# A change to a kernel

A Trainium2 kernel in raw Bass. Each change is traced through the code before it is run; then its result is given, and at the end why.

## The inputs

From the reference program:

~~~python
kernel_name = 'mk_cond_seq_d4_seqx_r4_9128f4'
~~~

The reference program's inputs, by name, type and shape:

~~~text
x: float32 [64, 64, 256]
cond_1024: float32 [64, 256]
fside_BxSx3_0: float32 [64, 64, 3]
L0_cond_W_mod: float32 [256, 1536]
L0_cond_b_mod: float32 [1536]
L0_cond_W_qkv: float32 [256, 3072]
L0_cond_W_out: float32 [1024, 256]
L0_cond_b_out: float32 [256]
L0_cond_W1: float32 [256, 1024]
L0_cond_b1: float32 [1024]
L0_cond_W2: float32 [1024, 256]
L0_cond_b2: float32 [256]
L1_cond_norm1_w: float32 [256]
L1_cond_qkv_w: float32 [768, 256]
L1_cond_q_norm_w: float32 [16]
L1_cond_k_norm_w: float32 [16]
L1_cond_proj_w: float32 [256, 256]
L1_cond_proj_b: float32 [256]
L1_cond_norm2_w: float32 [256]
L1_cond_w1: float32 [682, 256]
L1_cond_w3: float32 [682, 256]
L1_cond_w2: float32 [256, 682]
L1_cond_ada_w: float32 [1536, 256]
L1_cond_ada_b: float32 [1536]
L2_cond_in_proj_w: float32 [768, 256]
L2_cond_in_proj_b: float32 [768]
L2_cond_out_w: float32 [256, 256]
L2_cond_out_b: float32 [256]
L2_cond_mlp_w1: float32 [1024, 256]
L2_cond_mlp_b1: float32 [1024]
L2_cond_mlp_w2: float32 [256, 1024]
L2_cond_mlp_b2: float32 [256]
L2_cond_film_w: float32 [1536, 256]
L2_cond_film_b: float32 [1536]
L2_cond_tg_fc_w: float32 [1024, 256]
L2_cond_tg_fc_b: float32 [1024]
L2_cond_tg_out_w: float32 [256, 512]
L2_cond_tg_out_b: float32 [256]
L3_cond_ln_g: float32 [256]
L3_cond_ln_b: float32 [256]
L3_cond_W1: float32 [256, 256]
L3_cond_b1: float32 [256]
L3_cond_W2: float32 [256, 8192]
L3_cond_b2: float32 [8192]
~~~

## The kernel

This version passes the check below. Parts that the changes do not touch are left out, as marked.

~~~python
import numpy as np
import concourse.bass as bass
from concourse import mybir
from contextlib import ExitStack
F32 = mybir.dt.float32
F32R = mybir.dt.float32r
ACT = mybir.ActivationFunctionType
ALU = mybir.AluOpType
AXX = mybir.AxisListType.X
LN_EXP = "natural_log_exp_and_others"
P = 128
B, T, D = 64, 64, 256
N = B * T
DH = D // P
CH = 512
NCH = N // CH
CB = CH // T
# ... lines 18 to 30 left out
class Count:
    def __init__(self, handle):
        self.h, self.base = handle, CREDIT
    def at(self, n):
        return n + self.base
    def passed(self, n):
        self.base += n
def cond_stack_kernel(nc, io):
    ctx = ExitStack()
    with ctx:
# ... lines 41 to 50 left out
        MOD = [sb(f"MOD{l}", [P, 6, DH, B]) for l in range(3)]
# ... lines 52 to 63 left out
        f_xs, f_xh, f_xl, f_mean, f_d, f_dd, f_ss, f_sqh, f_sql, f_var, f_v, f_ln, f_rs = [
            count(n) for n in ("f_xs", "f_xh", "f_xl", "f_mean", "f_d", "f_dd", "f_ss", "f_sqh", "f_sql", "f_var", "f_v", "f_ln", "f_rs")]
        f_n1, f_n2, f_n3, f_n, f_m, f_h, f_hh, f_hl, h_done = [
            count(n) for n in ("f_n1", "f_n2", "f_n3", "f_n", "f_m", "f_h", "f_hh", "f_hl", "h_done")]
# ... lines 68 to 73 left out
        q_sb, ka_sb, kd_sb, va_sb, vd_sb = [count(n) for n in ("q_sb", "ka_sb", "kd_sb", "va_sb", "vd_sb")]
# ... lines 75 to 101 left out
        with ExitStack() as sc:
# ... lines 103 to 125 left out
            with nc.Block() as block:
                small = [(cT[:], io["condT"].rearrange("(k p) b -> p k b", p=P)), (bm[:], io["b_mods"]), (n12[:], io["norm_w"]),
                         (ident[:], io["ident"]), (hmask[:], io["hmask"]), (pos[:], io["pos"]),
                         (ada[:], io["cond"]), (bias_cols[:], io["bias_cols"]), (tgb[:], io["tg_b"]),
                         (gB[:], io["ln_gb"].rearrange("(o a) d -> o a d", o=1).to_broadcast([B, 2, D])),
                         (b1[:], io["l3_b1"]), (b2c[:], io["l3_b2c"]),
                         (b2r[:], io["l3_b2r"].rearrange("(o a) n -> o a n", o=1).to_broadcast([B, 2, D * RANK])),
# ... lines 133 to 228 left out
                def _(dve):
# ... lines 230 to 233 left out
                    step(nc.vector.tensor_reduce(st[:, 0:1], ada[:], AXX, ALU.add))
# ... lines 235 to 237 left out
                    step(nc.vector.tensor_reduce(st[:, 1:2], ada[:], AXX, ALU.add))
                    nc.vector.tensor_scalar(st[:, 2:3], st[:, 1:2], 1.0 / D, 1e-5, ALU.mult, ALU.add).then_inc(s_max.h, 1)
# ... lines 240 to 242 left out
                    step(nc.vector.tensor_scalar(an2[:], an, float(np.float32(1 / (2 * np.pi))), 12582912.0, ALU.mult, ALU.add))
                    step(nc.vector.tensor_scalar(an2[:], an2[:], 12582912.0, None, ALU.subtract))
                    for part in io["two_pi"]:
                        step(nc.vector.scalar_tensor_tensor(out=an.rearrange("p t a -> p (t a)"), in0=an2[:].rearrange("p t a -> p (t a)"),
                                                            scalar=-part, in1=an.rearrange("p t a -> p (t a)"), op0=ALU.mult, op1=ALU.add))
# ... lines 248 to 251 left out
                    nc.vector.tensor_scalar(an3[:], an3[:], -1.0, float(np.float32(np.pi / 2)), ALU.mult, ALU.add).then_inc(qk_n.h, 1)
                    for l in range(3):
                        for h in range(2):
                            u = l * 2 + h
                            dve.wait_ge(q_ps.h, q_ps.at(u + 1))
                            nc.vector.tensor_tensor(
                                MOD[l][:, 3 * h:3 * h + 3].rearrange("p a k b -> p (a k) b"),
                                bk[u % 2][:, 0:6 * B].rearrange("p (m b) -> p m b", b=B),
                                bm[:, l, 6 * h:6 * h + 6].unsqueeze(2).to_broadcast([P, 6, B]), ALU.add).then_inc(k_ps.h, 1)
                            dve.wait_ge(k_ps.h, k_ps.at(u + 1))
                            i = SC_A if h == 0 else SC_M
                            if l == 1:
                                for k in range(DH):
                                    step(nc.vector.tensor_scalar(MOD[l][:, i, k], MOD[l][:, i, k], 1.0, n12[:, h, k:k + 1], ALU.add, ALU.mult))
                            else:
                                step(nc.vector.tensor_scalar(MOD[l][:, i], MOD[l][:, i], 1.0, None, ALU.add))
# ... lines 268 to 270 left out
                    nc.vector.tensor_tensor(ada2[:], ada[:], gB[:, 1], ALU.add).then_inc(s_sub.h, 1)
                    for q in range(2):
                        for h in range(DH):
                            u = q * 2 + h
                            dve.wait_ge(a_ps.h, a_ps.at(u + 1))
                            nc.vector.tensor_tensor(
                                As[:, q, h].rearrange("p b r -> p r b"), BK[u % 2][:].rearrange("p (r b) -> p r b", b=B),
                                b2c[:, q, h].unsqueeze(2).to_broadcast([P, RANK, B]), ALU.add).then_inc(g_act.h, 1)
                    for q in range(2):
                        for n in range(4):
                            u = q * 4 + n
                            dve.wait_ge(s_ready.h, s_ready.at(u + 1))
                            nc.vector.tensor_tensor(Bs[:, q, n * 512:(n + 1) * 512], S2[0:B, u % 2, :],
                                                    b2r[:, q, n * 512:(n + 1) * 512], ALU.add).then_inc(g_hi.h, 1)
                    step_v.pending = step.n[0]
            d_in.passed(16 * n_small); w_in.passed(96); w_hi.passed(64); w_lo.passed(64)
            q_ps.passed(6); t4_ps.passed(1); o_ps.passed(1); a_ps.passed(4); s_ready.passed(8)
            q_sb.passed(1); p_exp.passed(1); step_a.passed(4); pt_sb.passed(1); o_sb.passed(1)
            step_v.passed(step_v.pending); ka_sb.passed(1); s_max.passed(1); qk_n.passed(1); k_ps.passed(6)
            s_sub.passed(1); g_act.passed(4); g_hi.passed(8); out_dma.passed(64)
        def tok(c):
            return bass.ds(c * CH, CH)
        def load_split(sp_list, scope):
# ... lines 294 to 309 left out
            def passed():
                w_st[0].passed(16 * ((n + 1) // 2)); w_st[1].passed(16 * (n // 2)); w_hi.passed(n); w_lo.passed(n)
            return sync, scalar, vector, n, passed
        class Front:
            def __init__(self, scope, l, i_sh, i_sc, centred, eps, mean_bank, var_bank, free_mean, free_var, h_free, keep_h=True, preload=False):
                tag = f"{nc.next_id()}"
                self.preload = preload
                self.l, self.i_sh, self.i_sc, self.centred, self.eps = l, i_sh, i_sc, centred, eps
                self.mean_bank, self.var_bank, self.free_mean, self.free_var, self.h_free = mean_bank, var_bank, free_mean, free_var, h_free
# ... lines 319 to 322 left out
                self.Tm = sb("Tm" + tag, [P, DH, CH], F32, scope)
                self.V1, self.V2, self.V3 = [sb(f"V{i}" + tag, [P, CH], F32, scope) for i in range(3)]
                self.H32 = [sb(f"H32_{i}" + tag, [P, DH, CH], F32, scope) for i in range(2 if keep_h else 1)]
                self.HH = [sb(f"HH_{i}" + tag, [P, DH, CH], F32R, scope) for i in range(2)]
                self.HL = [sb(f"HL_{i}" + tag, [P, DH, CH], F32R, scope) for i in range(2)]
            def h32(self, p):
                return self.H32[p % len(self.H32)]
            def _by_batch(self, i):
                return MOD[self.l][:, i]
# ... lines 332 to 335 left out
            def act_square(self, act, c):
                act.wait_ge(f_h.h, f_h.at(c))
                if self.centred:
                    act.wait_ge(f_d.h, f_d.at(c + 1))
                nc.scalar.activation(self.Tm[:], self.Dv[:] if self.centred else X[:, :, tok(c)], ACT.Square).then_inc(f_dd.h, 1)
# ... lines 341 to 344 left out
            def act_rstd(self, act, c):
                if self.preload:
                    nc.scalar.preload_act_table_set(LN_EXP)
                act.wait_ge(f_v.h, f_v.at(c + 1))
                nc.scalar.activation(self.V2[:], self.V1[:], ACT.Ln).then_inc(f_ln.h, 1)
                act.wait_ge(f_ln.h, f_ln.at(c + 1))
                nc.scalar.activation(self.V2[:], self.V2[:], ACT.Exp, scale=-0.5).then_inc(f_rs.h, 1)
            def act_hh(self, act, c, p):
                act.wait_ge(f_h.h, f_h.at(c + 1))
                nc.scalar.activation(self.HH[p][:], self.h32(p)[:], ACT.Copy).then_inc(f_hh.h, 1)
            def pool_xs(self, pool, c):
                pool.wait_ge(f_sql.h, f_sql.at(c))
                nc.gpsimd.tensor_tensor(self.XS[:], X[:, 0, tok(c)], X[:, 1, tok(c)], ALU.add).then_inc(f_xs.h, 1)
            def pool_xl(self, pool, c):
                pool.wait_ge(f_xh.h, f_xh.at(c + 1))
                nc.gpsimd.tensor_tensor(self.FB[:], self.XS[:], self.FA[:].bitcast(F32), ALU.subtract).then_inc(f_xl.h, 1)
            def pool_ss(self, pool, c):
                pool.wait_ge(f_dd.h, f_dd.at(c + 1))
                if not self.centred:
                    pool.wait_ge(f_sql.h, f_sql.at(c))
                nc.gpsimd.tensor_tensor(self.XS[:], self.Tm[:, 0], self.Tm[:, 1], ALU.add).then_inc(f_ss.h, 1)
# ... lines 366 to 378 stand in the diff
            def pe_mean(self, pe, c):
                if self.centred:
                    pe.wait_ge(f_xl.h, f_xl.at(c + 1))
                    self.free_mean(pe, c)
                    self._sum(self.mean_bank).then_inc(f_mean.h, 1)
            def pe_var(self, pe, c):
                pe.wait_ge(f_sql.h, f_sql.at(c + 1))
                self.free_var(pe, c)
                self._sum(self.var_bank).then_inc(f_var.h, 1)
# ... lines 388 to 394 stand in the diff
                dve.wait_ge(f_var.h, f_var.at(c + 1))
                nc.vector.tensor_scalar(self.V1[:], self.var_bank, self.eps, None, ALU.add).then_inc(f_v.h, 1)
            def dve_norm(self, dve, c):
                dve.wait_ge(f_rs.h, f_rs.at(c + 1))
                nc.vector.scalar_tensor_tensor(out=self.V3[:], in0=self.V2[:], scalar=-0.5, in1=self.V2[:], op0=ALU.mult, op1=ALU.mult).then_inc(f_n1.h, 1)
                dve.wait_ge(f_n1.h, f_n1.at(c + 1))
                nc.vector.tensor_tensor(self.V3[:], self.V3[:], self.V1[:], ALU.mult).then_inc(f_n2.h, 1)
                dve.wait_ge(f_n2.h, f_n2.at(c + 1))
                nc.vector.scalar_tensor_tensor(out=self.V3[:], in0=self.V3[:], scalar=1.5, in1=self.V2[:], op0=ALU.add, op1=ALU.mult).then_inc(f_n3.h, 1)
                dve.wait_ge(f_n3.h, f_n3.at(c + 1))
                r = self.V3[:].unsqueeze(1).to_broadcast([P, DH, CH])
# ... lines 406 to 422 stand in the diff
            def act_all(self, act, c, p, early=False):
                if self.centred:
                    self.act_xh(act, c)
                self.act_square(act, c)
                self.act_sqh(act, c)
                if not early:
                    self.act_rstd(act, c)
                    self.act_hh(act, c, p)
            def pool_all(self, pool, c, early=False):
                if self.centred:
                    self.pool_xs(pool, c)
                    self.pool_xl(pool, c)
# ... lines 435 to 455 stand in the diff
                body(2 * j + 1, 1, 2)
            body(NCH - 2, 0, 1)
            body(NCH - 1, 1, 0)
        def split3(out, w_hi_ap, w_lo_ap, x_hi, x_lo, first, last):
            nc.tensor.matmul(out, w_lo_ap, x_hi, start=first, stop=False)
# ... lines 461 to 466 left out
        def residual_half(c, l, m, i_g, bcol, RT, bank):
            nc.vector.scalar_tensor_tensor(
                out=RT[:, m].rearrange("p (b t) -> p b t", t=T), in0=bank[:, m].rearrange("p (b t) -> p b t", t=T),
                scalar=bias_cols[:, bcol + m:bcol + m + 1],
                in1=MOD[l][:, i_g, m, bass.ds(c * CB, CB)].unsqueeze(2).to_broadcast([P, CB, T]),
                op0=ALU.add, op1=ALU.mult).then_inc(out_taken.h, 1)
        def residual_pool(pool, c, RT):
            pool.wait_ge(out_taken.h, out_taken.at(2 * c + 2))
            nc.gpsimd.tensor_tensor(spare[:, 0:1], RT[:, 0, 0:1], RT[:, 1, 0:1], ALU.add).then_inc(spare_done.h, 1)
            pool.wait_ge(spare_done.h, spare_done.at(1))
            nc.gpsimd.tensor_tensor(X[:, :, tok(c)], X[:, :, tok(c)], RT[:], ALU.add).then_inc(x_added.h, 1)
        def attention0():
            with ExitStack() as sc:
# ... lines 480 to 487 left out
                KB = [sb(f"KB0_{i}", [P, CB, 2, T], scope=sc) for i in range(2)]
                VB = [sb(f"VB0_{i}", [P, CB, 2, 2, DH0], scope=sc) for i in range(2)]
# ... lines 490 to 500 left out
                def pe_proj(pe, G, jj, c, p, first):
                    if jj == 0:
                        pe.wait_ge(f_hl.h, f_hl.at(c + 1))
# ... lines 504 to 520 left out
                def pe_v(pe, G, jj, c, p):
                    for hf in range(2):
# ... lines 523 to 526 left out
                        for b in range(CB // 2):
                            for k in range(DH):
                                for h2 in range(2):
                                    bb = hf * CB // 2 + b
                                    last = nc.tensor.matmul(BK[hf][h2 * T:(h2 + 1) * T, b * P:(b + 1) * P],
                                                            fr.h32(p)[:, k, bb * T:(bb + 1) * T], WV[:, k, h2, jj:jj + 2, :],
# ... lines 533 to 555 left out
                def dve_v(dve, jj, c):
                    if jj % 2 == 0:
                        gr = c * 4 + jj // 2
                        for hf in range(2):
                            dve.wait_ge(v_ps.h, v_ps.at(2 * gr + hf + 1))
                            if not (isinstance(gr, int) and gr < 2):
# ... lines 562 to 568 stand in the diff
                    def body(c, p, more):
                        for j in range(2, PAIRS):
                            step(c, j, p, more)
                        for j in range(2):
                            step(c + 1, j, 1 - p, more, tail=True)
# ... lines 574 to 577 left out
                with nc.Block() as block:
# ... lines 579 to 584 left out
                    def _(pe):
                        for c in range(2):
# ... lines 587 to 590 left out
                            fr.pe_var(pe, c)
# ... lines 592 to 595 left out
                        def step(c, j, p, more, tail=False, first=False):
# ... lines 597 to 649 left out
                            if more == 2 and not first:
                                if j == M_MEAN:
                                    fr.pe_mean(pe, c + 2)
                                if j == M_VAR:
                                    fr.pe_var(pe, c + 1)
# ... lines 655 to 658 left out
                    def _(act):
# ... lines 660 to 666 left out
                        def step(c, j, p, more, tail=False, first=False):
# ... lines 668 to 685 left out
                            if more and not tail and not first and j == M_NORM:
                                fr.act_rstd(act, c + 1)
                            if more and not tail and j == M_HH:
                                fr.act_hh(act, c + 1, 1 - p)
# ... lines 690 to 700 left out
                    def _(dve):
                        fr.dve_all(dve, 0, 0)
                        fr.dve_all(dve, 1, 1, early=True)
                        fr.dve_v(dve, 1)
# ... lines 705 to 707 left out
                        dve_v(dve, 0, 0)
                        def step(c, j, p, more, tail=False, first=False):
                            g = c * PAIRS + j
                            if more or not tail:
# ... lines 712 to 716 left out
                                nc.vector.tensor_tensor(SP[j % 2][:].rearrange("p t a k -> p (t a) k"), sv,
                                                        mx[:, j % 2].unsqueeze(2).to_broadcast([P, TL * 2, T]), ALU.subtract).then_inc(s_sub.h, 1)
                            weights = (more or not tail or j == 0) and not (first and j == 0)
                            if weights:
                                i = (j + 1) % 2
                                dve.wait_ge(p_exp.h, p_exp.at(g))
                                nc.vector.tensor_reduce(sm[:, i], SP[i][:].rearrange("p t a k -> p (t a) k"), AXX, ALU.add).then_inc(p_sum.h, 1)
                                dve.wait_ge(p_sum.h, p_sum.at(g))
                                nc.vector.reciprocal(rs[:, i], sm[:, i]).then_inc(p_rec.h, 1)
# ... lines 726 to 733 stand in the diff
                                dve_proj(dve, g + 1, jn, cn)
                            if weights:
                                dve.wait_ge(o_ps.h, o_ps.at(g))
                                dve.wait_ge(p_rec.h, p_rec.at(g))
                                dve.wait_ge(ot_ps.h, ot_ps.at(g - 1))
                                nc.vector.tensor_tensor(OT[:], O.rearrange("p (a d) -> p a d", d=DH0),
                                                        rs[:, i].unsqueeze(2).to_broadcast([P, TL * 2, DH0]), ALU.mult).then_inc(o_sb.h, 1)
                            if ahead:
                                dve_v(dve, jn, cn)
                            if more and not tail and not first and j == M_NORM:
                                fr.dve_norm(dve, c + 1)
                            if more and not tail and j == M_HL:
                                fr.dve_hl(dve, c + 1, 1 - p)
                            if more == 2 and not first:
                                if not tail and j == M_D - 1:
                                    fr.dve_d(dve, c + 2)
                                if tail and j == M_VAR:
                                    fr.dve_v(dve, c + 1)
# ... lines 752 to 758 left out
                    def _(pool):
                        for i in range(2):
                            nc.gpsimd.memset(KB[i][:], 0.0).then_inc(step_p.h, 1)
                            nc.gpsimd.memset(VB[i][:], 0.0).then_inc(step_p.h, 1)
                        fr.pool_all(pool, 0)
                        fr.pool_all(pool, 1, early=True)
                        def body(c, p, more):
# ... lines 766 to 772 stand in the diff
                                fr.pool_sql(pool, c + 2)
                            residual_pool(pool, c, RT)
                        chunks(pool, body)
                fr.passed(); l_passed(); d_in.passed(16); step_p.passed(4)
                n = NCH * PAIRS
                for c in (q_ps, k_ps, q_sb, ka_sb, kd_sb, s_ready, s_max, s_sub, p_exp, p_sum, p_rec, pt_ps, pt_sb, o_ps, o_sb,
                          ot_ps, ot_hi, ot_lo, out_ready, v_ps, va_sb, vd_sb):
                    c.passed(n)
                out_taken.passed(2 * NCH); x_added.passed(NCH)
        def feed_forward(tag, l, kind, n_m, ins1, in2, centred, eps, bcol_in, bcol_out):
            with ExitStack() as sc:
# ... lines 784 to 787 left out
                h_free = lambda e, c: None if isinstance(c, int) and c < 2 else e.wait_ge(a_ps.h, a_ps.at(n_m * (c - 1)))
                MB, VBK = S2[:, 0, :], S2[:, 1, :]
                fr = Front(sc, l, SH_M, SC_M, centred, eps, MB, VBK,
                           lambda pe, c: pe.wait_ge(f_d.h, f_d.at(c)), lambda pe, c: pe.wait_ge(f_v.h, f_v.at(c)), h_free, keep_h=False, preload=True)
# ... lines 792 to 808 left out
                def h_x(eng, c, p):
                    if eng is nc.scalar:
                        if not (isinstance(c, int) and c < 2):
                            h_free(eng, c)
                        nc.scalar.activation(fr.HH[p][:], X[:, :, tok(c)], ACT.Copy).then_inc(f_hh.h, 1)
                    else:
# ... lines 815 to 824 stand in the diff
                    @block.sync
                    def _(sp):
                        l_sync(sp)
                    @block.tensor
                    def _(pe):
                        def up(G, m, c, p, first):
                            if m == 0:
                                pe.wait_ge(f_hl.h, f_hl.at(c + 1))
# ... lines 833 to 841 left out
                        if not gate:
                            for c in range(2):
                                fr.pe_mean(pe, c)
                                fr.pe_var(pe, c)
                        pe.wait_ge(w_lo.h, w_lo.at(n_w))
                        up(0, 0, 0, 0, True)
                        def body(c, p, more):
                            for m in range(n_m):
# ... lines 850 to 863 left out
                                if more == 2 and not gate and m == M_SQL:
                                    fr.pe_var(pe, c + 2)
                        chunks(pe, body)
                    @block.scalar
                    def _(act):
# ... lines 869 to 874 left out
                        def body(c, p, more):
                            for m in range(n_m):
# ... lines 877 to 893 left out
                                if more and m == M_RSTD:
                                    fr.act_rstd(act, c + 1)
                                if more and m == M_HH:
                                    fr.act_hh(act, c + 1, 1 - p)
# ... lines 898 to 906 left out
                    def _(dve):
# ... lines 908 to 913 left out
                        def body(c, p, more):
                            for m in range(n_m):
                                g = c * n_m + m
                                gf = Gf[m % 2][:]
                                if not gate and more and m == M_VAR:
                                    fr.dve_v(dve, c + 1)
# ... lines 920 to 933 left out
                                dve.wait_ge(g_hi.h, g_hi.at(g + 1))
                                nc.vector.tensor_tensor(Gl[m % 2][:], gf, Gh[m % 2][:].bitcast(F32), ALU.subtract).then_inc(g_lo.h, 1)
                                if gate:
                                    if more and m == 0:
                                        h_x(dve, c + 1, 1 - p)
# ... lines 939 to 946 stand in the diff
                                    fr.dve_d(dve, c + 2)
                            dve.wait_ge(g_used.h, g_used.at((c + 1) * n_m))
                            if gate:
                                for mo in range(DH):
                                    nc.vector.scalar_tensor_tensor(out=X[:, mo, tok(c)], in0=O2[:, mo, :], scalar=bias_cols[:, bcol_out + mo:bcol_out + mo + 1],
                                                                   in1=X[:, mo, tok(c)], op0=ALU.add, op1=ALU.add).then_inc(out_taken.h, 1)
# ... lines 953 to 956 left out
                    def _(pool):
                        if not gate:
                            fr.pool_all(pool, 0)
                            fr.pool_all(pool, 1, early=True)
                        def body(c, p, more):
# ... lines 962 to 968 stand in the diff
                                fr.pool_ss(pool, c + 2)
                                fr.pool_sql(pool, c + 2)
                            residual_pool(pool, c, RT)
                        if not gate:
                            chunks(pool, body)
                if gate:
                    f_hh.passed(NCH); f_hl.passed(NCH)
                else:
                    fr.passed(); x_added.passed(NCH)
                l_passed()
                n = NCH * n_m
                for c in (a_ps, g_hi, g_lo, g_used):
                    c.passed(n)
                g_act.passed(2 * n if gate else n)
                if kind != "gelu":
                    g_mul.passed(n)
                out_taken.passed(2 * NCH)
        def attention12(l):
            with ExitStack() as sc:
# ... lines 988 to 1021 left out
                def pe_proj(pe, tt, t, c, p, first):
                    if t == 0:
                        pe.wait_ge(f_hl.h, f_hl.at(c + 1))
# ... lines 1025 to 1031 left out
                def pe_v(pe, tt, t, c, p, first):
                    if not first:
                        pe.wait_ge(va_sb.h, va_sb.at(tt)); pe.wait_ge(vd_sb.h, vd_sb.at(tt))
                    for b in range(2):
                        for k in range(DH):
                            for h2 in range(2):
                                last = nc.tensor.matmul(VBK[h2 * T:(h2 + 1) * T, b * P:(b + 1) * P],
                                                        fr.h32(p)[:, k, t * P + b * T:t * P + (b + 1) * T], WV[:, k, h2],
# ... lines 1040 to 1060 left out
                def dve_v(dve, tt, t):
                    dve.wait_ge(v_ps.h, v_ps.at(tt + 1))
                    if not (isinstance(tt, int) and tt < 2):
                        dve.wait_ge(o_ps.h, o_ps.at(tt - 3))
                    if l == 2:
                        for half in range(2):
                            nc.vector.tensor_tensor(VB[t][half * T:(half + 1) * T, :, :, half, 0:DH1], v_src(half),
                                                    VBI[half * T:(half + 1) * T].unsqueeze(1).to_broadcast([T, 2, PAIRS, DH1]),
                                                    ALU.add).then_inc((va_sb, vd_sb)[half].h, 1)
                    else:
                        nc.vector.tensor_copy(VB[t][T:P, :, :, 1, 0:DH1], v_src(1)).then_inc(vd_sb.h, 1)
                def dve_sum(dve, tt):
                    if l == 1:
                        dve.wait_ge(sq_sb.h, sq_sb.at(tt + 1))
                        nc.vector.tensor_reduce(SS[:, 0], SQ[:], AXX, ALU.add).then_inc(ss_sum.h, 1)
                        dve.wait_ge(ss_sum.h, ss_sum.at(tt + 1))
                        nc.vector.tensor_scalar(SS[:, 0], SS[:, 0], 1.0 / DH1, 1e-6, ALU.mult, ALU.add).then_inc(ss_eps.h, 1)
                def dve_qk(dve, tt, t):
                    qk = QKB[:].rearrange("p (h d) -> p h d", d=DH1)
                    if l == 1:
# ... lines 1081 to 1085 left out
                        nc.vector.scalar_tensor_tensor(out=SS[:, 3], in0=SS[:, 2], scalar=1.5, in1=SS[:, 1], op0=ALU.add, op1=ALU.mult).then_inc(ss_r.h, 1)
# ... lines 1087 to 1091 left out
                    if l == 1:
                        nc.vector.tensor_tensor(QN[t % 2][:], qk, SS[:, 3].unsqueeze(2).to_broadcast([P, 2 * H, DH1]), ALU.mult).then_inc(qk_n.h, 1)
                    else:
                        nc.vector.tensor_tensor(QN[t % 2][:], qk, WN[:], ALU.add).then_inc(qk_n.h, 1)
                def pool_rope(pool, tt, t):
                    pool.wait_ge(qk_n.h, qk_n.at(tt + 1))
                    q = QN[t % 2]
                    if l == 1:
# ... lines 1100 to 1102 left out
                        cs = rope_c1[:, bass.ds(tt, 1), :].to_broadcast([P, 2 * H, n])
                        sn = rope_s1[:, bass.ds(tt, 1), :].rearrange("p o (a i) -> p o a i", i=2)
                        qv = q[:, :, 0:n].rearrange("p h (a i) -> p h a i", i=2)
                        bv = RB[:, :, 0:n].rearrange("p h (a i) -> p h a i", i=2)
                        halves = [(bv[:, :, :, i], qv[:, :, :, 1 - i], sn[:, :, :, i].to_broadcast([P, 2 * H, n // 2])) for i in range(2)]
                    else:
                        n = DH1
                        cs = RC[:, 0:1, :].to_broadcast([P, 2 * H, n])
                        halves = [(RB[:, :, 8 * i:8 * i + 8], q[:, :, 8 - 8 * i:16 - 8 * i], RC[:, 1:2, 8 * i:8 * i + 8].to_broadcast([P, 2 * H, 8]))
# ... lines 1112 to 1118 left out
                    nc.gpsimd.tensor_tensor(q[:, :, 0:n], RA[:, :, 0:n], RB[:, :, 0:n], ALU.add).then_inc(rc.h, 1)
# ... lines 1120 to 1128 left out
                with nc.Block() as block:
                    @block.sync
                    def _(sp):
                        sp.dma_start(WV[:], io[f"l{l}_wv"].rearrange("(k p) (a n) -> p k a n", p=P, a=2)).then_inc(d_in.h, 16)
                        sp.dma_start(WN[:], io[f"l{l}_qkrow"].rearrange("(o h) d -> o h d", o=1).to_broadcast([P, 2 * H, DH1])).then_inc(d_in.h, 16)
                        if l == 2:
                            for half in range(2):
                                sp.dma_start(VBI[half * T:(half + 1) * T], io["l2_vrow"][half:half + 1].to_broadcast([T, PAIRS, DH1])).then_inc(d_in.h, 16)
# ... lines 1137 to 1140 left out
                    def _(pe):
                        for c in range(2):
                            fr.pe_mean(pe, c)
                            fr.pe_var(pe, c)
# ... lines 1145 to 1198 left out
                        def step(c, t, p, more, tail=False, first=False):
# ... lines 1200 to 1202 left out
                            if more or not tail:
                                pe.wait_ge(q_sb.h, q_sb.at(tt + 1))
                                pe.wait_ge(kd_sb.h, kd_sb.at(2 * tt + 2))
                                pe.wait_ge(s_sub.h, s_sub.at(tt))
                                for g in range(2):
                                    for b in range(2):
                                        last = nc.tensor.matmul(SB_[b * T:(b + 1) * T, g, :], QT[t % 2][:, g, b * T:(b + 1) * T],
                                                                KB[t % 2][:, g, b].rearrange("p h k -> p (h k)"), start=True, stop=True)
# ... lines 1211 to 1216 stand in the diff
                            if ahead(t, more, tail, 1):
                                qk_t(pe, tt + 1, (t + 1) % TL)
                            if t != 1 and not first:
                                out_t(pe, tt - 2, (t - 2) % TL, 2)
                            if ahead(t, more, tail, 2):
                                pe_v(pe, tt + 2, (t + 2) % TL, c + (t + 2) // TL, (p + (t + 2) // TL) % 2, False)
                            if not first:
# ... lines 1224 to 1231 stand in the diff
                                    pe.wait_ge(f_v.h, f_v.at(c + more))
                                project(1, 0)
                                out_t(pe, tt - 1, prev, 1)
                        for t in range(2):
                            pe_proj(pe, t, t, 0, 0, t == 0)
# ... lines 1237 to 1241 left out
                    def _(act):
# ... lines 1243 to 1257 left out
                        def step(c, t, p, more, tail=False, first=False):
                            tt = c * TL + t
                            prev = (t - 1) % TL
                            if ahead(t, more, tail, 2):
                                act_square(act, tt + 2)
                                act_root(act, tt + 2)
                            if not first:
                                for i, bank in enumerate((TR_PA, TR_PB)):
# ... lines 1266 to 1271 stand in the diff
                                fr.act_sqh(act, c + 2)
                            if ahead(t, more, tail, 1):
                                q_t(tt + 1, (t + 1) % TL)
                            if t != 1 and not first:
                                oh(tt - 2, (t - 2) % TL, c)
# ... lines 1277 to 1292 stand in the diff
                            act_root(act, t)
                        q_t(0, 0)
                        fr.act_rstd(act, 1)
                        step(0, 0, 0, 2, first=True)
                        chunks(act, steps(step, lambda c, more: None))
                    @block.vector
                    def _(dve):
                        fr.dve_all(dve, 0, 0)
                        fr.dve_all(dve, 1, 1, early=True)
                        fr.dve_v(dve, 1)
# ... lines 1303 to 1305 left out
                        def spread_k(tt, t):
                            dve.wait_ge(q_sb.h, q_sb.at(tt + 1))
                            dve.wait_ge(s_ready.h, s_ready.at(tt - 1))
                            for g in range(2):
                                src = TR_T4[:, (2 + g) * P:(3 + g) * P].rearrange("p (b k) -> p b k", b=2)
                                nc.vector.tensor_tensor(KB[t % 2][:, g], src.unsqueeze(2).to_broadcast([P, 2, 8, T]),
                                                        hmask[:].unsqueeze(1).unsqueeze(3).to_broadcast([P, 2, 8, T]), ALU.mult).then_inc(kd_sb.h, 1)
# ... lines 1313 to 1316 left out
                        def step(c, t, p, more, tail=False, first=False):
# ... lines 1318 to 1323 left out
                                sv = SB_[:].rearrange("p g (h k) -> p (g h) k", k=T)
                                nc.vector.tensor_reduce(mx[:, t % 2], sv, AXX, ALU.max).then_inc(s_max.h, 1)
                            if ahead(t, more, tail, 2):
                                dve_qk(dve, tt + 2, (t + 2) % TL)
                            if more or not tail:
# ... lines 1329 to 1336 stand in the diff
                                ol(tt - 2, (t - 2) % TL)
                            if more and t == 1:
# ... lines 1339 to 1346 stand in the diff
                                dve.wait_ge(o_ps.h, o_ps.at(tt))
                                ov = O.rearrange("p (h d) -> p h d", d=DH1 + 1)
                                nc.vector.reciprocal(rs[:], ov[:, :, DH1]).then_inc(p_rec.h, 1)
                                dve.wait_ge(p_rec.h, p_rec.at(tt))
                                dve.wait_ge(ot_ps.h, ot_ps.at(tt - 1))
# ... lines 1352 to 1359 stand in the diff
                                dve.wait_ge(out_ready.h, out_ready.at(2 * c + i + 1))
                                residual_half(c, l, m, G_A, BC[f"b_out{l}"], RT, O2)
                        for t in range(2):
                            dve_sum(dve, t)
                            dve_v(dve, t, t)
# ... lines 1365 to 1367 left out
                        fr.dve_norm(dve, 1)
                        chunks(dve, steps(step, residual))
                    @block.gpsimd
                    def _(pool):
# ... lines 1372 to 1383 left out
                        def step(c, t, p, more, tail=False, first=False):
# ... lines 1385 to 1388 left out
                                fr.pool_ss(pool, c + 2)
                            if ahead(t, more, tail, 2):
                                pool_rope(pool, tt + 2, (t + 2) % TL)
                            if more == 2 and t == 1 and l == 2:
                                fr.pool_xl(pool, c + 2)
# ... lines 1394 to 1400 stand in the diff
                for c in (q_ps, v_ps, t4_ps, q_sb, va_sb, vd_sb, qk_n, rc, ra, s_ready, s_max, s_sub, p_exp, p_rec, o_ps, o_sb, ot_ps, ot_hi, ot_lo):
                    c.passed(NT)
                for c in (kd_sb, pt_ps, pt_sb, rb):
                    c.passed(2 * NT)
                if l == 1:
                    for c in (qk_w, sq_sb, ss_sum, ss_eps, ss_ln, ss_exp, ss_n1, ss_n2, ss_r):
                        c.passed(NT)
                out_ready.passed(2 * NCH); out_taken.passed(2 * NCH); x_added.passed(NCH)
        def low_rank():
            with ExitStack() as sc:
# ... lines 1411 to 1418 left out
                def mask(c):
                    return bmask[:, CB * (c % 2):CB * (c % 2) + CB].unsqueeze(2).to_broadcast([P, CB, T])
                with nc.Block() as block:
                    @block.sync
                    def _(sp):
# ... lines 1424 to 1429 left out
                        for c in range(NCH):
                            sp.wait_ge(x_added.h, x_added.at(2 * c + 2))
                            sp.dma_start(outT[:, :, c * CH:(c + 1) * CH], XO[c % 2][:]).then_inc(out_st[c % 2].h, 16)
                        sp.wait_ge(out_st[0].h, out_st[0].at(8 * NCH))
                        sp.wait_ge(out_st[1].h, out_st[1].at(8 * NCH))
                    @block.tensor
                    def _(pe):
                        pe.wait_ge(d_in.h, d_in.at(80))
                        for c in range(NCH):
# ... lines 1439 to 1460 left out
                    def _(act):
                        for c in range(NCH):
# ... lines 1463 to 1468 left out
                    def _(dve):
                        dve.wait_ge(d_in.h, d_in.at(80))
                        for c in range(NCH):
# ... lines 1472 to 1480 left out
                            for m in range(DH):
                                dve.wait_ge(o_ps.h, o_ps.at(2 * c + m + 1))
                                nc.vector.tensor_tensor(XO[c % 2][:, m], O2[:, m, :], X[:, m, c * CH:(c + 1) * CH], ALU.add).then_inc(x_added.h, 1)
# ... lines 1484 to 1556 left out
~~~

## The check

Each version is built for the chip and then run in the instruction-level simulator with its race detector on. The run must end, and the outputs must be finite and agree with the reference within bounds. A version can fail by a data race, a semaphore race, a deadlock, NaN or inf, wrong values, a read of memory that it has not written, or a refusal by the build. The simulator fills memory that was never written with NaN and refuses most reads of bytes that still belong to an earlier tile.

## Change 1, to the kernel above

~~~diff
--- before.py
+++ after.py
@@ -366,13 +366,22 @@
             def pool_sql(self, pool, c):
                 pool.wait_ge(f_sqh.h, f_sqh.at(c + 1))
                 nc.gpsimd.tensor_tensor(self.FB[:], self.XS[:], self.FA[:].bitcast(F32), ALU.subtract).then_inc(f_sql.h, 1)
-            def pool_scale(self, pool, c):
+            def pool_h(self, pool, c, p):
                 pool.wait_ge(f_n.h, f_n.at(c + 1))
-                pool.wait_ge(f_sql.h, f_sql.at(c + 1))
                 for k in range(DH):
                     m = MOD[self.l][:, self.i_sc, k, bass.ds(c * CB, CB)].unsqueeze(2).to_broadcast([P, CB, T])
                     nc.gpsimd.tensor_tensor(self.Tm[:, k].rearrange("p (b t) -> p b t", t=T),
                                             self.Dv[:, k].rearrange("p (b t) -> p b t", t=T), m, ALU.mult).then_inc(f_m.h, 1)
+                pool.wait_ge(f_m.h, f_m.at(2 * c + 2))
+                self.h_free(pool, c)
+                if len(self.H32) == 1:
+                    pool.wait_ge(f_hl.h, f_hl.at(c))
+                h = self.h32(p)
+                for k in range(DH):
+                    m = MOD[self.l][:, self.i_sh, k, bass.ds(c * CB, CB)].unsqueeze(2).to_broadcast([P, CB, T])
+                    last = nc.gpsimd.tensor_tensor(h[:, k].rearrange("p (b t) -> p b t", t=T),
+                                                   self.Tm[:, k].rearrange("p (b t) -> p b t", t=T), m, ALU.add)
+                last.then_inc(f_h.h, 1)
             def _sum(self, bank):
                 nc.tensor.matmul(bank, mean_w[:], self.FB[:], start=True, stop=False)
                 return nc.tensor.matmul(bank, mean_w[:], self.FA[:], start=False, stop=True)
@@ -388,7 +397,7 @@
             def dve_d(self, dve, c):
                 if self.centred:
                     dve.wait_ge(f_mean.h, f_mean.at(c + 1))
-                    dve.wait_ge(f_m.h, f_m.at(2 * c))
+                    dve.wait_ge(f_h.h, f_h.at(c))
                     nc.vector.tensor_tensor(self.Dv[:], X[:, :, tok(c)], self.mean_bank.unsqueeze(1).to_broadcast([P, DH, CH]),
                                             ALU.subtract).then_inc(f_d.h, 1)
             def dve_v(self, dve, c):
@@ -406,17 +415,8 @@
                 if self.centred:
                     nc.vector.tensor_tensor(self.Dv[:], self.Dv[:], r, ALU.mult).then_inc(f_n.h, 1)
                 else:
-                    dve.wait_ge(f_m.h, f_m.at(2 * c))
+                    dve.wait_ge(f_h.h, f_h.at(c))
                     nc.vector.tensor_tensor(self.Dv[:], X[:, :, tok(c)], r, ALU.mult).then_inc(f_n.h, 1)
-            def dve_h(self, dve, c, p):
-                dve.wait_ge(f_m.h, f_m.at(2 * c + 2))
-                self.h_free(dve, c)
-                h = self.h32(p)
-                for k in range(DH):
-                    m = MOD[self.l][:, self.i_sh, k, bass.ds(c * CB, CB)].unsqueeze(2).to_broadcast([P, CB, T])
-                    last = nc.vector.tensor_tensor(h[:, k].rearrange("p (b t) -> p b t", t=T),
-                                                   self.Tm[:, k].rearrange("p (b t) -> p b t", t=T), m, ALU.add)
-                last.then_inc(f_h.h, 1)
             def dve_hl(self, dve, c, p):
                 dve.wait_ge(f_hh.h, f_hh.at(c + 1))
                 nc.vector.tensor_tensor(self.HL[p][:], self.h32(p)[:], self.HH[p][:].bitcast(F32), ALU.subtract).then_inc(f_hl.h, 1)
@@ -435,21 +435,20 @@
                 self.pool_ss(pool, c)
                 self.pool_sql(pool, c)
                 if not early:
-                    self.pool_scale(pool, c)
+                    self.pool_h(pool, c, 0)
             def dve_all(self, dve, c, p, early=False):
                 self.dve_d(dve, c)
                 if not early:
                     self.dve_v(dve, c)
                     self.dve_norm(dve, c)
-                    self.dve_h(dve, c, p)
                     self.dve_hl(dve, c, p)
             def passed(self):
                 if self.centred:
                     for c in (f_xs, f_xh, f_xl, f_mean, f_d):
                         c.passed(NCH)
+                f_m.passed(2 * NCH)
                 for c in (f_dd, f_ss, f_sqh, f_sql, f_var, f_v, f_ln, f_rs, f_n1, f_n2, f_n3, f_n, f_h, f_hh, f_hl):
                     c.passed(NCH)
-                f_m.passed(2 * NCH)
         def chunks(eng, body):
             with eng.Fori(0, NCH // 2 - 1) as j:
                 body(2 * j, 0, 2)
@@ -562,7 +561,7 @@
                                 dve.wait_ge(o_ps.h, o_ps.at(2 * gr - 2))
                             nc.vector.tensor_copy(VB[(jj // 2) % 2][T:P, 4 * hf:4 * hf + 4, :, 1, :],
                                                   BK[hf][T:P, :].rearrange("p (b r d) -> p b r d", b=4, r=2)).then_inc(vd_sb.h, 1)
-                M_NORM, M_H, M_HH, M_HL = 2, 4, 4, 5
+                M_NORM, M_HH, M_HL = 2, 4, 5
                 M_XH, M_MEAN, M_D, M_SQ, M_SQH = 3, 4, 5, 5, 6
                 M_SQL, M_VAR = 7, 1
                 def steps(step, residual):
@@ -726,8 +725,6 @@
                             if not first:
                                 dve.wait_ge(ot_hi.h, ot_hi.at(g - 1))
                                 nc.vector.tensor_tensor(OL[:], TRB[:], OH[:].bitcast(F32), ALU.subtract).then_inc(ot_lo.h, 1)
-                            if more and not tail and j == M_H:
-                                fr.dve_h(dve, c + 1, 1 - p)
                             ahead = (not tail and (more or j < PAIRS - 1)) or (tail and more)
                             if ahead:
                                 cn, jn, pn = nxt(c, j, p)
@@ -766,7 +763,7 @@
                             if more == 2:
                                 fr.pool_xs(pool, c + 2)
                             if more:
-                                fr.pool_scale(pool, c + 1)
+                                fr.pool_h(pool, c + 1, 1 - p)
                             if more == 2:
                                 fr.pool_xl(pool, c + 2)
                                 fr.pool_ss(pool, c + 2)
@@ -815,10 +812,10 @@
                         eng.wait_ge(f_hh.h, f_hh.at(c + 1))
                         nc.vector.tensor_tensor(fr.HL[p][:], X[:, :, tok(c)], fr.HH[p][:].bitcast(F32), ALU.subtract).then_inc(f_hl.h, 1)
                 if centred:
-                    M_VAR, M_RSTD, M_NORM, M_H, M_HH, M_HL = 0, 0, 1, 3, 3, 4
+                    M_VAR, M_RSTD, M_NORM, M_HH, M_HL = 0, 0, 1, 4, 4
                     M_XH, M_MEAN, M_D, M_SQ, M_SQH, M_SQL = 1, 3, 4, 5, 6, 7
                 else:
-                    M_VAR, M_RSTD, M_NORM, M_H, M_HH, M_HL = 0, 0, 1, 2, 3, 3
+                    M_VAR, M_RSTD, M_NORM, M_HH, M_HL = 0, 0, 1, 3, 3
                     M_SQ, M_SQH, M_SQL = 3, 4, 5
                 dual = n_in == 2
                 with nc.Block() as block:
@@ -939,8 +936,6 @@
                                     continue
                                 if more and m == M_NORM:
                                     fr.dve_norm(dve, c + 1)
-                                if more and m == M_H:
-                                    fr.dve_h(dve, c + 1, 1 - p)
                                 if more and m == M_HL:
                                     fr.dve_hl(dve, c + 1, 1 - p)
                                 if more == 2 and centred and m == M_D:
@@ -962,7 +957,7 @@
                             if more == 2 and centred:
                                 fr.pool_xs(pool, c + 2)
                             if more:
-                                fr.pool_scale(pool, c + 1)
+                                fr.pool_h(pool, c + 1, 1 - p)
                             if more == 2:
                                 if centred:
                                     fr.pool_xl(pool, c + 2)
@@ -1211,6 +1206,8 @@
                                 last.then_inc(s_ready.h, 1)
                             if more == 2 and t == 2:
                                 fr.pe_mean(pe, c + 2)
+                            if more == 2 and tail:
+                                fr.pe_var(pe, c + 1)
                             prev = (t - 1) % TL
                             if not first:
                                 weights_t(pe, tt - 1, prev, more or not tail)
@@ -1224,8 +1221,6 @@
                                 if t == 1:
                                     pe.wait_ge(out_taken.h, out_taken.at(2 * c))
                                 weigh(pe, tt - 1, prev)
-                            if more == 2 and t == 3:
-                                fr.pe_var(pe, c + 2)
                             if tail:
                                 pe.wait_ge(ot_hi.h, ot_hi.at(tt - 2)); pe.wait_ge(ot_lo.h, ot_lo.at(tt - 2))
                                 if more:
@@ -1266,6 +1261,8 @@
                                     act.wait_ge(pt_ps.h, pt_ps.at(2 * tt - 1 + i))
                                     act.wait_ge(o_ps.h, o_ps.at(tt - 1))
                                     nc.scalar.activation(PT[:, 4 * i:4 * i + 4].rearrange("p r q -> p (r q)"), bank[:], ACT.Copy).then_inc(pt_sb.h, 1)
+                            if more and t == 1:
+                                fr.act_hh(act, c + 1, 1 - p)
                             if more == 2 and t == 1 and l == 2:
                                 fr.act_xh(act, c + 2)
                             if more == 2 and t == 3:
@@ -1277,16 +1274,14 @@
                             if more or not tail:
                                 act.wait_ge(s_sub.h, s_sub.at(tt + 1))
                                 nc.scalar.activation(SP[t % 2][:], SP[t % 2][:], ACT.Exp, scale=DH1 ** -0.5).then_inc(p_exp.h, 1)
-                            if more and t == 1:
-                                fr.act_hh(act, c + 1, 1 - p)
                             if ahead(t, more, tail, 2):
                                 act_v(act, tt + 2, (t + 2) % TL)
                             if tail:
                                 oh(tt - 1, prev, c)
                             if more == 2 and t == 2:
                                 fr.act_square(act, c + 2)
-                            if more == 2 and t == 3:
-                                fr.act_rstd(act, c + 2)
+                            if more == 2 and tail:
+                                fr.act_rstd(act, c + 1)
                         for t in range(2):
                             act_square(act, t)
                             act_v(act, t, t)
@@ -1329,8 +1324,8 @@
                                 dve.wait_ge(s_max.h, s_max.at(tt + 1))
                                 dve.wait_ge(pt_ps.h, pt_ps.at(2 * tt - 2))
                                 nc.vector.tensor_tensor(SP[t % 2][:], sv, mx[:, t % 2].unsqueeze(2).to_broadcast([P, H, T]), ALU.subtract).then_inc(s_sub.h, 1)
-                            if more and t == 1:
-                                fr.dve_h(dve, c + 1, 1 - p)
+                            if more == 2 and tail:
+                                fr.dve_v(dve, c + 1)
                             if ahead(t, more, tail, 1):
                                 spread_k(tt + 1, (t + 1) % TL)
                             if t != 1 and not first:
@@ -1339,8 +1334,6 @@
                                 fr.dve_hl(dve, c + 1, 1 - p)
                             if more == 2 and t == 2:
                                 fr.dve_d(dve, c + 2)
-                            if more == 2 and tail:
-                                fr.dve_norm(dve, c + 1)
                             if ahead(t, more, tail, 2):
                                 dve_v(dve, tt + 2, (t + 2) % TL)
                             if not first:
@@ -1352,8 +1345,8 @@
                                 nc.vector.tensor_tensor(OT[:], ov[:, :, 0:DH1], rs[:].unsqueeze(2).to_broadcast([P, H, DH1]), ALU.mult).then_inc(o_sb.h, 1)
                             if tail:
                                 ol(tt - 1, prev)
-                            if more == 2 and t == 3:
-                                fr.dve_v(dve, c + 2)
+                            if more == 2 and tail:
+                                fr.dve_norm(dve, c + 1)
                         def residual(c, more):
                             dve.wait_ge(x_added.h, x_added.at(c))
                             for i, m in enumerate((1, 0)):
@@ -1394,7 +1387,7 @@
                             if more == 2 and t == 3:
                                 fr.pool_sql(pool, c + 2)
                             if more == 2 and t == 0:
-                                fr.pool_scale(pool, c + 1)
+                                fr.pool_h(pool, c + 1, 1 - p)
                         step(0, 0, 0, 2, first=True)
                         chunks(pool, steps(step, lambda c, more: residual_pool(pool, c, RT)))
                 fr.passed(); l_passed(); d_in.passed(n_d); step_p.passed(2 * TL); step_a.passed(TL)
~~~

### Trace

1. The diff in order.
 - `pool_scale` becomes `pool_h`: it drops the `f_sql.at(c + 1)` wait and adds a self wait on `f_m`, `h_free`, an `f_hl.at(c)` wait for a single `H32`, then two Pool adds into `H32` with one `f_h` increment.
 - `dve_d` and the uncentred `dve_norm`: wait on `f_h.at(c)` instead of `f_m.at(2 * c)`.
 - `dve_h` is deleted, with its calls in `dve_all`, attention0, feed_forward and attention12. `pool_all` calls `pool_h(pool, c, 0)`. `f_m.passed` only moves.
 - `M_H` goes. Centred feed_forward `M_HH` goes from 3 to 4.
 - attention12: `pe_var`, `dve_v`, `act_rstd` of chunk c+2 move from t == 3 to the tail as c+1. `dve_norm` moves to the end of the DVE tail. `act_hh` moves earlier in the t == 1 step. Pool calls `pool_h` at t == 0.

2. Legality of the new adds. Inputs are `Tm` and `MOD`, output is `H32`, all fp32 in SBUF. The Trainium skill's PSUM page bars GpSimd from PSUM, and no operand is there. The broadcast of `MOD[...].unsqueeze(2)` has the form already used by the multiply. No buffer is added.

3. Is Tm read before Pool wrote it? Two multiplies each do `.then_inc(f_m.h, 1)`. For c=0 the wait is `f_m.at(2)`, for c=1 4, for c=7 16. Both halves are counted before the first add, and the GPSIMD page's warning about consecutive Pool instructions is met by a real semaphore wait.

4. Does one `last.then_inc(f_h.h, 1)` cover k=0? The GPSIMD page has every core finish its share of N before its share of N+1, and completion needs all eight cores. So k=1 complete means k=0 complete, and `f_h` covers both halves.

5. The dropped `f_sql` wait. Pool overwrites `Tm`, read by `pool_ss(c)`. The surviving wait is `f_n.at(c + 1)`. The chain backwards: `f_n` follows the `f_rs` wait, `act_rstd` waits `f_v`, `dve_v` waits `f_var`, and `pe_var` has `pe.wait_ge(f_sql.h, f_sql.at(c + 1))`. The old wait is implied, also for XS, FA and FB.

6. H32 reuse with `keep_h=False` (feed_forward): one buffer. Its readers for chunk c-1 are `act_hh` and `dve_hl`. `f_hl.at(c)` means chunks 0..c-1 are done, and `dve_hl` itself waited `f_hh`. c=0: count 0, passes. c=1: count 1, raised by `dve_all(0)` before any loop. c=7: count 7. HH/HL slots: `h_free` is `a_ps.at(n_m * (c - 1))`, awaited by Pool before `f_h`; `act_hh` waits `f_h` and `dve_hl` waits `f_hh`, so the order carries over.

7. H32 reuse with two slots (attention). Chunk c takes the slot of c-2, whose readers are Act, DVE and PE's `pe_v`. The guard is `h_free`, whose definition there is left out. It takes the engine as argument in its printed form and is called with the same c. Previously DVE program order also put `dve_hl(c-2)` first. Now `pe_proj` waits `f_hl.at(c + 1)` before its matmuls, so a PE count in `h_free` would carry it. Independently, `pool_h(c)` waits `f_n.at(c + 1)`, incremented by DVE. In attention12 `dve_norm(c)` is in a tail long after `dve_hl(c-2)`; in attention0 it is at j=2 of chunk c-1, after `dve_hl(c-2)` at j=5 of chunk c-3. Since DVE is strict FIFO, `f_n` covers `dve_hl`, which covers `act_hh`.

8. Dv and Tm for the next chunk. `f_h.at(c)` is after `f_m` = 2c on Pool, so `dve_d` and `dve_norm` wait more, not less. `act_square` keeps `f_h.at(c)`, which now marks Pool's last read of Tm.

9. Does the stronger wait close a cycle at the start? Pool 0: xs, xl, ss, sql, then `pool_h(0)` waits `f_n` = 1. DVE 0: d, v, norm gives it with no need of `f_h` (count 0). Act then copies hh, DVE does hl. `dve_d(1)` waits `f_h` = 1, already issued on Pool, and `pool_xs(1)` follows it. No cycle.

10. attention0 loop, c=0: Pool issues xs(2), h(1), xl(2). DVE norm(1) at j=2; Act `act_xh` at j=3 needs only `f_xs` from Pool; Act hh at j=4 waits `f_h` = 2; PE mean(2) at j=4 waits `f_xl`, after h(1); DVE d(2) at j=4. Everything waits on norm at j=2, which is earlier on DVE.

11. feed_forward centred: norm m=1, xh m=1, mean m=3, hh and hl m=4, d m=4, square m=5. `pool_h(c+1)` needs norm at m=1, `a_ps` = n_m*c (earlier chunks) and `f_hl` = c+1 (previous chunk). Nothing from m≥2. Uncentred: hh and hl at 3, also downstream. Does gate mode call any of it? It skips Pool and uses `h_x`, so no.

12. attention12 indices. `step(0, 0, 0, 2, first=True)` and the t=1 handling show a body of t=1..3 followed by a tail step at t=0 of c+1; the `steps` body is left out. Tail of body 0 has c=1: `pe_var(2)`, `dve_v(2)`, `act_rstd(2)`, `dve_norm(2)`, `pool_h(2, 0)`. Before: the first three at t=3 with c+2=2. Same chunk. Chunk 1 comes from the prelude, with `pool_h(1, 1)` in the first step. Body 5 (more=2) handles chunk 7; bodies 6 and 7 handle none. Counts end at NCH=8.

13. attention12 tail for a cycle. PE: scores, `pe_var` (waits `f_sql` = 3, Pool at t=3), weights, weigh, then `f_v.at(c + more)` = at(3), project. DVE: max, qk, subtract, `dve_v(2)` gives `f_v` = 3, spread, weights, `ol`, norm. Act: probabilities, exp, `oh`, `act_rstd` waits `f_v`. DVE's wait for `f_var` needs only PE after scores; PE's wait for `f_v` comes after what DVE needs. No loop. The variance bank is occupied within the former interval, t=3 to the `f_v` wait, so no new PSUM neighbour appears.

14. `act_hh(c+1)` early at t=1. Act blocks on `f_h`, from Pool t=0, from norm at the DVE tail end, from `act_rstd` of Act t=0. Do DVE or Pool of t=0 need Act at t=1? `spread_k(tt + 1)` at t=0 needs `q_t(tt+1)` in Act t=0; `o_ps` needs `pt_sb` in Act t=0. `spread_k` of DVE t=1 needs Act's t=1 `q_t` after hh, but is not upstream of `pool_h`. Act's t=1 probability copies come first and depend on the earlier exp. FA: `act_xh(c+2)` follows `act_rstd`, which saw `f_v`, hence `pe_var` done with FA.

15. Semaphores: after the opening `CREDIT`, `f_h` now has Pool as its only incrementer and `f_m` still Pool alone; `passed` totals match, 8 and 16.

16. Weighing. No fault was followed to a failure. The riskiest access is Pool's write of the reused `H32`; it is closed by `pool.wait_ge(f_hl.h, f_hl.at(c))` for one slot and by `f_n` plus `self.h_free(pool, c)` for two. The residue is the left-out `h_free` in attention and the left-out attention12 schedule. The forecast is a pass.

Verdict before the run: it passes the check (chance of passing: 82 in 100).

### Result

The version passed the check.

## Why change 1 passed

A near version failed with a data race:

~~~text
RaceCondition: Single-core race (core 0)
READ(H32_16694) without proper synchronization with prior op WRITE(H32_16694) which is Pool instruction #233, but this READ is only synchronized with Pool instructions through #230.
Prior Instruction I-9833 :  PL TensorTensor out=[dt.float32@H32_16694_set:[[1024, 128], [1, 512]]] in=[dt.float32@Tm6694_set:[[1024, 128], [1, 512]], dt.float32@MOD1_set:R[Pool_tmp_9836][[768, 128], [1, 8], [0, 64]]] op=AluOpType.add 
[cut]
~~~

From that version to this one:

~~~diff
--- before.py
+++ after.py
@@ -352,5 +352,4 @@
             def act_hh(self, act, c, p):
                 act.wait_ge(f_h.h, f_h.at(c + 1))
-                act.wait_ge(f_hl.h, f_hl.at(c))
                 nc.scalar.activation(self.HH[p][:], self.h32(p)[:], ACT.Copy).then_inc(f_hh.h, 1)
             def pool_xs(self, pool, c):
@@ -376,4 +375,6 @@
                 pool.wait_ge(f_m.h, f_m.at(2 * c + 2))
                 self.h_free(pool, c)
+                if len(self.H32) == 1:
+                    pool.wait_ge(f_hl.h, f_hl.at(c))
                 h = self.h32(p)
                 for k in range(DH):
@@ -1387,5 +1388,5 @@
                                 fr.pool_sql(pool, c + 2)
                             if more == 2 and t == 0:
-                                fr.pool_h(pool, c + 1, p if tail else 1)
+                                fr.pool_h(pool, c + 1, 1 - p)
                         step(0, 0, 0, 2, first=True)
                         chunks(pool, steps(step, lambda c, more: residual_pool(pool, c, RT)))
~~~

The easiest break is the slot that Pool fills in attention12. Passing line: `fr.pool_h(pool, c + 1, 1 - p)`. If the unprinted tail step follows the attention0 pattern, `step(c + 1, j, 1 - p, more, tail=True)`, the tail of body 0 carries c=1, p=1, so Pool writes chunk 2 into `H32[0]`, and `H32[1]` stays with chunk 1.

The near version passed `p if tail else 1`. Its first, non-tail step gave slot 1 for chunk 1, as now. Each tail step gave its own p: chunk 2 into `H32[1]` while chunk 1 was still being read there.

The message agrees. The written tensor is `H32_1` with tag 6694, which exists only where two buffers are kept, and `MOD1` together with two buffers means attention12(1). The register offset in `MOD1` points to a call inside the loop. Pool #233 is the add into `H32_1`; the read is ordered only through #230. The reader is not named; a `pe_v` matmul on chunk 1 is likely.

The rule comes from the message: a read must be ordered behind the write it follows. In the passing code, where two slots are kept, a reader of chunk c's slot waits, directly or through `f_hh` or `f_hl`, for that chunk's `f_h` count, and the next write to the slot belongs to chunk c+2.

The trace in hindsight. The forecast was right. Step 12 decided it, by working out the tail call as `pool_h(2, 0)`, the other slot from chunk 1's; step 7 had treated reuse after two chunks. Steps 7, 12 and 16 rested on left-out lines: the attention `h_free` and the attention12 `steps` body. Step 10's "`act_xh` at j=3 needs only `f_xs`" is a guess, since `act_xh` is not printed. The pass settles those doubts for the simulator run; a chip run is not shown.

To carry over. When the write of a two-slot buffer moves to another engine's step function, work out the slot index for the first, the plain and the tail call, and check that each chunk's writer and readers name the same slot.
